# Weight decoder of the layer-0 MLP: piece width doubled to 512 columns, scratch buffers merged or made single, and the split between the two phases rescaled

A Trainium2 kernel in raw Bass, reviewed for correctness before it was run.

## The reference

~~~python
import numpy as np
import jax
import jax.numpy as jnp
def _softmax(x, axis=-1):
    return jax.nn.softmax(x, axis=axis)
def _gelu(x):
    return jax.nn.gelu(x, approximate=True)
def _silu(x):
    return jax.nn.silu(x)
def _sigmoid(x):
    return jax.nn.sigmoid(x)
def _layernorm(x, axis=-1, eps=1e-05):
    m = jnp.mean(x, axis=axis, keepdims=True)
    v = jnp.var(x, axis=axis, keepdims=True)
    return (x - m) / jnp.sqrt(v + eps)
def _scatter_add(tgt, idx, src, axis=0):
    return tgt.at[idx].add(src)
def _segment_sum(src, seg, n):
    return jax.ops.segment_sum(src, seg, n)
kernel_name = 'mk_seq_preln_d2_jaxref_r8_33eab3'
def setup_inputs(seed: int=0):
    np.random.seed(seed)
    _w = jnp.asarray
    def _L0_attn_setup():
        import jax, jax.numpy as jnp
        import numpy as np
        D_MODEL = 256
        N_HEADS = 16
        D_HEAD = D_MODEL // N_HEADS
        B, S = (2, 256)
        EPS = 1e-05
        def _mhsa(X, ln_g, ln_b, Wq, bq, Wk, bk, Wv, bv, Wo, bo):
            n_ctx = X.shape[-2]
            mu = jnp.mean(X, axis=-1, keepdims=True)
            var = jnp.mean(jnp.square(X - mu), axis=-1, keepdims=True)
            Xn = (X - mu) * jax.lax.rsqrt(var + EPS) * ln_g + ln_b
            def split_heads(t):
                return t.reshape(t.shape[:-1] + (N_HEADS, D_HEAD)).swapaxes(-2, -3)
            Q = split_heads(Xn @ Wq + bq)
            K = split_heads(Xn @ Wk + bk)
            V = split_heads(Xn @ Wv + bv)
            scores = jnp.einsum('bhqd,bhkd->bhqk', Q, K) / jnp.sqrt(jnp.float32(D_HEAD))
            causal = jnp.tril(jnp.ones((n_ctx, n_ctx), dtype=bool))
            scores = jnp.where(causal, scores, jnp.float32(-jnp.inf))
            A = jax.nn.softmax(scores, axis=-1)
            AV = jnp.einsum('bhqk,bhkd->bhqd', A, V)
            AV = AV.swapaxes(-2, -3).reshape(X.shape[:-1] + (D_MODEL,))
            return AV @ Wo + bo
        key = jax.random.key(seed)
        ks = jax.random.split(key, 10)
        sd = 1.0 / np.sqrt(D_MODEL)
        inp = {'X': jax.random.normal(ks[0], (B, S, D_MODEL), dtype=jnp.float32), 'ln_g': jnp.ones((D_MODEL,), jnp.float32), 'ln_b': jnp.zeros((D_MODEL,), jnp.float32), 'Wq': jax.random.uniform(ks[1], (D_MODEL, D_MODEL), jnp.float32, -sd, sd), 'bq': jax.random.uniform(ks[2], (D_MODEL,), jnp.float32, -sd, sd), 'Wk': jax.random.uniform(ks[3], (D_MODEL, D_MODEL), jnp.float32, -sd, sd), 'bk': jax.random.uniform(ks[4], (D_MODEL,), jnp.float32, -sd, sd), 'Wv': jax.random.uniform(ks[5], (D_MODEL, D_MODEL), jnp.float32, -sd, sd), 'bv': jax.random.uniform(ks[6], (D_MODEL,), jnp.float32, -sd, sd), 'Wo': jax.random.uniform(ks[7], (D_MODEL, D_MODEL), jnp.float32, -sd, sd), 'bo': jax.random.uniform(ks[8], (D_MODEL,), jnp.float32, -sd, sd)}
        return inp
    _L0_attn_in = _L0_attn_setup()
    def _L0_ffn_setup():
        import jax, jax.numpy as jnp
        import numpy as np
        BLOCK_SIZE = 32
        HIDDEN_SIZE = 256
        MLP_DIM = 2048
        NVFP4_LUT = jnp.array([0.0, 0.5, 1.0, 1.5, 2.0, 3.0, 4.0, 6.0, 0.0, -0.5, -1.0, -1.5, -2.0, -3.0, -4.0, -6.0], dtype=jnp.float32)
        def dequant_nvfp4(W_packed, scales, block=BLOCK_SIZE):
            N = W_packed.shape[0]
            low = W_packed & 15
            high = W_packed >> 4 & 15
            idx = jnp.stack([low, high], axis=-1).reshape(N, -1)
            vals = NVFP4_LUT[idx]
            K = vals.shape[1]
            vals = vals.reshape(N, K // block, block) * scales[:, :, None]
            return vals.reshape(N, K)
        key = jax.random.key(seed)
        ks = jax.random.split(key, 7)
        x = jax.random.normal(ks[0], (4, 32, HIDDEN_SIZE), dtype=jnp.float32)
        gate_W_packed = jax.random.randint(ks[1], (MLP_DIM, HIDDEN_SIZE // 2), 0, 32, dtype=jnp.int32)
        gate_scales = jax.random.uniform(ks[2], (MLP_DIM, HIDDEN_SIZE // BLOCK_SIZE), dtype=jnp.float32) * 0.1 + 0.001
        up_W_packed = jax.random.randint(ks[3], (MLP_DIM, HIDDEN_SIZE // 2), 0, 32, dtype=jnp.int32)
        up_scales = jax.random.uniform(ks[4], (MLP_DIM, HIDDEN_SIZE // BLOCK_SIZE), dtype=jnp.float32) * 0.1 + 0.001
        down_W_packed = jax.random.randint(ks[5], (HIDDEN_SIZE, MLP_DIM // 2), 0, 32, dtype=jnp.int32)
        down_scales = jax.random.uniform(ks[6], (HIDDEN_SIZE, MLP_DIM // BLOCK_SIZE), dtype=jnp.float32) * 0.1 + 0.001
        return {'x': x, 'gate_W_packed': gate_W_packed, 'gate_scales': gate_scales, 'up_W_packed': up_W_packed, 'up_scales': up_scales, 'down_W_packed': down_W_packed, 'down_scales': down_scales}
    _L0_ffn_in = _L0_ffn_setup()
    def _L1_attn_setup():
        import jax, jax.numpy as jnp
        import numpy as np
        IN_FEATURES = 256
        HEAD_NUM = 64
        D = IN_FEATURES // HEAD_NUM
        SCALE = float(np.sqrt(D))
        key = jax.random.key(seed)
        ks = jax.random.split(key, 9)
        F = IN_FEATURES
        x = jax.random.normal(ks[0], (4, 128, F), dtype=jnp.float32)
        w = lambda k: jax.random.normal(k, (F, F), dtype=jnp.float32) * 0.02
        b = lambda k: jax.random.normal(k, (F,), dtype=jnp.float32) * 0.01
        return {'x': x, 'Wq': w(ks[1]), 'bq': b(ks[2]), 'Wk': w(ks[3]), 'bk': b(ks[4]), 'Wv': w(ks[5]), 'bv': b(ks[6]), 'Wo': w(ks[7]), 'bo': b(ks[8])}
    _L1_attn_in = _L1_attn_setup()
    def _L1_ffn_setup():
        import jax, jax.numpy as jnp
        import numpy as np
        HIDDEN = 256
        FFN = 176
        N_EXPERTS = 64
        TOP_K = 6
        N_SHARED = 2
        SHARED_FFN = FFN * N_SHARED
        ROUTED_SCALING = 1.0
        EPS = 1e-20
        def _moe_forward(x, gate_w, w_gate_up, w_down, ws_gate_up, ws_down):
            T = x.shape[0]
            logits = jnp.einsum('th,eh->te', x.astype(jnp.float32), gate_w.astype(jnp.float32))
            scores = jax.nn.softmax(logits, axis=-1)
            topk_w, topk_ids = jax.lax.top_k(scores, TOP_K)
            topk_w = topk_w / (jnp.sum(topk_w, axis=-1, keepdims=True) + EPS)
            topk_w = topk_w * ROUTED_SCALING
            comb = jnp.zeros((T, N_EXPERTS), dtype=x.dtype)
            comb = comb.at[jnp.arange(T)[:, None], topk_ids].add(topk_w.astype(x.dtype))
            gu = jnp.einsum('th,efh->tef', x, w_gate_up)
            g, u = (gu[..., :FFN], gu[..., FFN:])
            act = jax.nn.silu(g) * u
            act = act * comb[:, :, None]
            routed = jnp.einsum('tef,ehf->th', act, w_down)
            sgu = jnp.einsum('th,fh->tf', x, ws_gate_up)
            sg, su = (sgu[..., :SHARED_FFN], sgu[..., SHARED_FFN:])
            shared = jnp.einsum('tf,hf->th', jax.nn.silu(sg) * su, ws_down)
            return routed + shared
        key = jax.random.key(seed)
        k0, k1, k2, k3, k4, k5 = jax.random.split(key, 6)
        hidden_states = jax.random.normal(k0, (1, 32, HIDDEN), dtype=jnp.float32)
        gate_w = jax.random.normal(k1, (N_EXPERTS, HIDDEN), dtype=jnp.float32) * 0.05
        w_gate_up = jax.random.normal(k2, (N_EXPERTS, 2 * FFN, HIDDEN), dtype=jnp.float32) * 0.02
        w_down = jax.random.normal(k3, (N_EXPERTS, HIDDEN, FFN), dtype=jnp.float32) * 0.02
        ws_gate_up = jax.random.normal(k4, (2 * SHARED_FFN, HIDDEN), dtype=jnp.float32) * 0.02
        ws_down = jax.random.normal(k5, (HIDDEN, SHARED_FFN), dtype=jnp.float32) * 0.02
        return {'hidden_states': hidden_states, 'gate_w': gate_w, 'w_gate_up': w_gate_up, 'w_down': w_down, 'ws_gate_up': ws_gate_up, 'ws_down': ws_down}
    _L1_ffn_in = _L1_ffn_setup()
    _d = {'L0_attn_X': _L0_attn_in['X'], 'L0_attn_ln_g': _L0_attn_in['ln_g'], 'L0_attn_ln_b': _L0_attn_in['ln_b'], 'L0_attn_Wq': _L0_attn_in['Wq'], 'L0_attn_bq': _L0_attn_in['bq'], 'L0_attn_Wk': _L0_attn_in['Wk'], 'L0_attn_bk': _L0_attn_in['bk'], 'L0_attn_Wv': _L0_attn_in['Wv'], 'L0_attn_bv': _L0_attn_in['bv'], 'L0_attn_Wo': _L0_attn_in['Wo'], 'L0_attn_bo': _L0_attn_in['bo'], 'L0_ffn_gate_W_packed': _L0_ffn_in['gate_W_packed'], 'L0_ffn_gate_scales': _L0_ffn_in['gate_scales'], 'L0_ffn_up_W_packed': _L0_ffn_in['up_W_packed'], 'L0_ffn_up_scales': _L0_ffn_in['up_scales'], 'L0_ffn_down_W_packed': _L0_ffn_in['down_W_packed'], 'L0_ffn_down_scales': _L0_ffn_in['down_scales'], 'L1_attn_Wq': _L1_attn_in['Wq'], 'L1_attn_bq': _L1_attn_in['bq'], 'L1_attn_Wk': _L1_attn_in['Wk'], 'L1_attn_bk': _L1_attn_in['bk'], 'L1_attn_Wv': _L1_attn_in['Wv'], 'L1_attn_bv': _L1_attn_in['bv'], 'L1_attn_Wo': _L1_attn_in['Wo'], 'L1_attn_bo': _L1_attn_in['bo'], 'L1_ffn_gate_w': _L1_ffn_in['gate_w'], 'L1_ffn_w_gate_up': _L1_ffn_in['w_gate_up'], 'L1_ffn_w_down': _L1_ffn_in['w_down'], 'L1_ffn_ws_gate_up': _L1_ffn_in['ws_gate_up'], 'L1_ffn_ws_down': _L1_ffn_in['ws_down']}
    _x0 = _d['L0_attn_X']
    _d['L0_attn_X'] = jax.random.normal(jax.random.fold_in(jax.random.key(seed), 1), (4, 512, 256), dtype=_x0.dtype)
    del _x0
    return _d
def reference(L0_attn_X, L0_attn_ln_g, L0_attn_ln_b, L0_attn_Wq, L0_attn_bq, L0_attn_Wk, L0_attn_bk, L0_attn_Wv, L0_attn_bv, L0_attn_Wo, L0_attn_bo, L0_ffn_gate_W_packed, L0_ffn_gate_scales, L0_ffn_up_W_packed, L0_ffn_up_scales, L0_ffn_down_W_packed, L0_ffn_down_scales, L1_attn_Wq, L1_attn_bq, L1_attn_Wk, L1_attn_bk, L1_attn_Wv, L1_attn_bv, L1_attn_Wo, L1_attn_bo, L1_ffn_gate_w, L1_ffn_w_gate_up, L1_ffn_w_down, L1_ffn_ws_gate_up, L1_ffn_ws_down):
    def _L0_attn_ref(X, ln_g, ln_b, Wq, bq, Wk, bk, Wv, bv, Wo, bo):
        import jax, jax.numpy as jnp
        import numpy as np
        D_MODEL = 256
        N_HEADS = 16
        D_HEAD = D_MODEL // N_HEADS
        B, S = (2, 256)
        EPS = 1e-05
        def _mhsa(X, ln_g, ln_b, Wq, bq, Wk, bk, Wv, bv, Wo, bo):
            n_ctx = X.shape[-2]
            mu = jnp.mean(X, axis=-1, keepdims=True)
            var = jnp.mean(jnp.square(X - mu), axis=-1, keepdims=True)
            Xn = (X - mu) * jax.lax.rsqrt(var + EPS) * ln_g + ln_b
            def split_heads(t):
                return t.reshape(t.shape[:-1] + (N_HEADS, D_HEAD)).swapaxes(-2, -3)
            Q = split_heads(Xn @ Wq + bq)
            K = split_heads(Xn @ Wk + bk)
            V = split_heads(Xn @ Wv + bv)
            scores = jnp.einsum('bhqd,bhkd->bhqk', Q, K) / jnp.sqrt(jnp.float32(D_HEAD))
            causal = jnp.tril(jnp.ones((n_ctx, n_ctx), dtype=bool))
            scores = jnp.where(causal, scores, jnp.float32(-jnp.inf))
            A = jax.nn.softmax(scores, axis=-1)
            AV = jnp.einsum('bhqk,bhkd->bhqd', A, V)
            AV = AV.swapaxes(-2, -3).reshape(X.shape[:-1] + (D_MODEL,))
            return AV @ Wo + bo
        return _mhsa(X, ln_g, ln_b, Wq, bq, Wk, bk, Wv, bv, Wo, bo)
    def _L0_ffn_ref(x, gate_W_packed, gate_scales, up_W_packed, up_scales, down_W_packed, down_scales):
        import jax, jax.numpy as jnp
        import numpy as np
        BLOCK_SIZE = 32
        HIDDEN_SIZE = 256
        MLP_DIM = 2048
        NVFP4_LUT = jnp.array([0.0, 0.5, 1.0, 1.5, 2.0, 3.0, 4.0, 6.0, 0.0, -0.5, -1.0, -1.5, -2.0, -3.0, -4.0, -6.0], dtype=jnp.float32)
        def dequant_nvfp4(W_packed, scales, block=BLOCK_SIZE):
            N = W_packed.shape[0]
            low = W_packed & 15
            high = W_packed >> 4 & 15
            idx = jnp.stack([low, high], axis=-1).reshape(N, -1)
            vals = NVFP4_LUT[idx]
            K = vals.shape[1]
            vals = vals.reshape(N, K // block, block) * scales[:, :, None]
            return vals.reshape(N, K)
        B, S, H = x.shape
        xt = x.reshape(B * S, H)
        Wg = dequant_nvfp4(gate_W_packed, gate_scales)
        Wu = dequant_nvfp4(up_W_packed, up_scales)
        Wd = dequant_nvfp4(down_W_packed, down_scales)
        gate = jnp.einsum('th,nh->tn', xt, Wg)
        up = jnp.einsum('th,nh->tn', xt, Wu)
        gelu = jnp.tanh(0.7978845608028654 * (gate + 0.044715 * gate ** 3)) * gate * 0.5 + gate * 0.5
        inter = gelu * up
        out = jnp.einsum('tn,hn->th', inter, Wd)
        return out.reshape(B, S, H)
    def _L1_attn_ref(x, Wq, bq, Wk, bk, Wv, bv, Wo, bo):
        import jax, jax.numpy as jnp
        import numpy as np
        IN_FEATURES = 256
        HEAD_NUM = 64
        D = IN_FEATURES // HEAD_NUM
        SCALE = float(np.sqrt(D))
        B, S, F = x.shape
        d = D
        h = F // d
        q = x @ Wq + bq
        k = x @ Wk + bk
        v = x @ Wv + bv
        def to_heads(t):
            return t.reshape(B, S, d, h).transpose(0, 2, 1, 3)
        q, k, v = (to_heads(q), to_heads(k), to_heads(v))
        scores = jnp.einsum('bdsh,bdth->bdst', q, k) / SCALE
        weights = jax.nn.softmax(scores, axis=-1)
        feats = jnp.einsum('bdst,bdth->bdsh', weights, v)
        feats = feats.transpose(0, 2, 1, 3).reshape(B, S, F)
        return feats @ Wo + bo
    def _L1_ffn_ref(hidden_states, gate_w, w_gate_up, w_down, ws_gate_up, ws_down):
        import jax, jax.numpy as jnp
        import numpy as np
        HIDDEN = 256
        FFN = 176
        N_EXPERTS = 64
        TOP_K = 6
        N_SHARED = 2
        SHARED_FFN = FFN * N_SHARED
        ROUTED_SCALING = 1.0
        EPS = 1e-20
        def _moe_forward(x, gate_w, w_gate_up, w_down, ws_gate_up, ws_down):
            T = x.shape[0]
            logits = jnp.einsum('th,eh->te', x.astype(jnp.float32), gate_w.astype(jnp.float32))
            scores = jax.nn.softmax(logits, axis=-1)
            topk_w, topk_ids = jax.lax.top_k(scores, TOP_K)
            topk_w = topk_w / (jnp.sum(topk_w, axis=-1, keepdims=True) + EPS)
            topk_w = topk_w * ROUTED_SCALING
            comb = jnp.zeros((T, N_EXPERTS), dtype=x.dtype)
            comb = comb.at[jnp.arange(T)[:, None], topk_ids].add(topk_w.astype(x.dtype))
            gu = jnp.einsum('th,efh->tef', x, w_gate_up)
            g, u = (gu[..., :FFN], gu[..., FFN:])
            act = jax.nn.silu(g) * u
            act = act * comb[:, :, None]
            routed = jnp.einsum('tef,ehf->th', act, w_down)
            sgu = jnp.einsum('th,fh->tf', x, ws_gate_up)
            sg, su = (sgu[..., :SHARED_FFN], sgu[..., SHARED_FFN:])
            shared = jnp.einsum('tf,hf->th', jax.nn.silu(sg) * su, ws_down)
            return routed + shared
        B, S, H = hidden_states.shape
        x = hidden_states.reshape(-1, H)
        out = _moe_forward(x, gate_w, w_gate_up, w_down, ws_gate_up, ws_down)
        return out.reshape(B, S, H)
    x = L0_attn_X
    x = x + _L0_attn_ref(_layernorm(x, axis=-1), L0_attn_ln_g, L0_attn_ln_b, L0_attn_Wq, L0_attn_bq, L0_attn_Wk, L0_attn_bk, L0_attn_Wv, L0_attn_bv, L0_attn_Wo, L0_attn_bo)
    x = x + _L0_ffn_ref(_layernorm(x, axis=-1), L0_ffn_gate_W_packed, L0_ffn_gate_scales, L0_ffn_up_W_packed, L0_ffn_up_scales, L0_ffn_down_W_packed, L0_ffn_down_scales)
    x = x + _L1_attn_ref(_layernorm(x, axis=-1), L1_attn_Wq, L1_attn_bq, L1_attn_Wk, L1_attn_bk, L1_attn_Wv, L1_attn_bv, L1_attn_Wo, L1_attn_bo)
    x = x + _L1_ffn_ref(_layernorm(x, axis=-1), L1_ffn_gate_w, L1_ffn_w_gate_up, L1_ffn_w_down, L1_ffn_ws_gate_up, L1_ffn_ws_down)
    return x
_drawn_inputs = setup_inputs
def setup_inputs(seed=0):
    import zlib
    import numpy as np
    out = dict(_drawn_inputs(seed))
    spreads = {'L0_attn_ln_g': (1.0, 0.6), 'L0_attn_ln_b': (0.0, 0.1)}
    factors = {'L0_attn_bq': 8.0,
     'L0_attn_bk': 64.0,
     'L1_attn_Wq': 8.0,
     'L1_attn_bq': 8.0,
     'L1_attn_Wk': 8.0,
     'L1_attn_bk': 64.0,
     'L1_attn_Wv': 8.0,
     'L1_attn_bv': 22.056,
     'L1_attn_Wo': 8.0,
     'L1_attn_bo': 61.878,
     'L1_ffn_gate_w': 8.0,
     'L1_ffn_w_gate_up': 8.0,
     'L1_ffn_w_down': 8.0,
     'L1_ffn_ws_gate_up': 8.0,
     'L1_ffn_ws_down': 8.0}
    for name, (base, spread) in spreads.items():
        noise = np.random.default_rng([zlib.crc32(name.encode()), seed]).standard_normal(out[name].shape)
        drawn = base * np.exp(spread * noise) if base else spread * noise
        out[name] = jnp.asarray(drawn.astype(out[name].dtype))
    for name, factor in factors.items():
        out[name] = (out[name] * factor).astype(out[name].dtype)
    return out
~~~

## The kernel before

This version passed the check below.

Parts that the change does not touch are left out, as marked.

~~~python
from contextlib import ExitStack
import numpy as np
import concourse.bass as bass
from concourse import mybir
F32 = mybir.dt.float32
F32R = mybir.dt.float32r
BF16 = mybir.dt.bfloat16
I32 = mybir.dt.int32
U32 = mybir.dt.uint32
ALU = mybir.AluOpType
ACT = mybir.ActivationFunctionType
AX_X = mybir.AxisListType.X
P = 128
D = 256
T = 2048
S = 512
B = T // S
CT = 4
CHUNK = CT * P
NCH = T // CHUNK
KD = D // P
NTT = T // P
LN_EPS = 1e-5
NEG = -1e30
class Scope:
    def __init__(self, nc, ctx, tag):
        self.nc, self.ctx, self.tag = nc, ctx, tag
    def sbuf(self, name, shape, dt=F32):
        return self.ctx.enter_context(self.nc.sbuf_tensor(f"{self.tag}_{name}", shape, dt))
    def psum(self, name, shape, dt=F32):
        return self.ctx.enter_context(self.nc.psum_tensor(f"{self.tag}_{name}", shape, dt))
    def sem(self, name):
        return self.ctx.enter_context(self.nc.semaphore(f"{self.tag}_{name}"))
# ... lines 34 to 63 left out
class NormStats:
# ... lines 65 to 77 left out
    def on_vector(self, dve, tile, turn=0):
# ... lines 79 to 83 left out
        dve.drain()
        dve.tensor_scalar(self.var[:, :], self.mv[:, :, 1], LN_EPS, None, ALU.add)
        dve.drain()
        dve.reciprocal(self.inv[:, :], self.var[:, :]).then_inc(self.inv_done, 1)
# ... lines 88 to 101 left out
def project_qkv(nc, tag, x_sb, ident, w, affine, q_dram, k_dram, v_dram, heads, pitch):
    hd = D // heads
    with ExitStack() as ctx:
        s = Scope(nc, ctx, tag)
        ns = NormStats(s)
        ns2 = NormStats(s, tag="2") if affine else None
        wt = [s.sbuf(f"w{n}", [P, KD, D]) for n in "qkv"]
        bqk = s.sbuf("bqk", [P, 2, KD])
        bv = s.sbuf("bv", [P, D])
        xo = s.sbuf("xo", [P, CT, D]) if affine else None
        x1 = s.sbuf("x1", [P, CT, D]) if affine else None
        gb = s.sbuf("gb", [P, 2, D]) if affine else None
        xn = s.sbuf("xn", [P, CT, D])
        xt = s.sbuf("xt", [P, KD, CHUNK])
# ... lines 116 to 137 left out
        NQ = 2 * KD
# ... lines 139 to 168 left out
        def _(dve):
# ... lines 170 to 191 left out
            def body(c, more):
# ... lines 193 to 201 left out
                for b in range(2):
                    dve.wait_ge(v_done, c * 2 + b + 1)
                    dve.tensor_tensor(v4[:, 2 * b:2 * b + 2, :, 0:hd],
                                      ps_v[:, b, :, :].rearrange("p i (h c) -> p i h c", c=hd),
                                      bv[:, :].rearrange("p (h c) -> p h c", c=hd).unsqueeze(1)
                                      .to_broadcast([P, 2, heads, hd]), ALU.add).then_inc(v_written, 1)
            norm(0)
            dve.wait_ge(qk_weights_loaded, 16 * 4)
# ... lines 210 to 213 left out
        def _(act):
# ... lines 215 to 218 left out
            def copy_xt(c):
                act.wait_ge(transposed, c + 1)
                wait(act, v_done, c * 2)
                act.activation(xt[:, :, :], ps_t[:, :, :], ACT.Copy).then_inc(xt_ready, 1)
            def body(c, more):
                if more:
# ... lines 225 to 268 left out
UNITS = 16
UF = 64
SLOTS = 4
NEG_ROW = 96
# ... lines 273 to 283 left out
def attention(nc, tag, ident, ident_bf, mask_q, q_dram, k_dram, v_dram, att_dram,
# ... lines 285 to 292 left out
    with ExitStack() as ctx:
# ... lines 294 to 307 left out
        ps_tr = s.psum("ps_tr", [P, S])
        zero_rows_set = [[None, s.sem(f"k_zero_rows_set{z}")] for z in range(SLOTS)]
        stack_set = [[s.sem(f"{n}_stack_set{z}") for n in "qk"] for z in range(SLOTS)]
        qk_loaded = [s.sem(f"qk_loaded{z}") for z in range(SLOTS)]
# ... lines 312 to 350 left out
        def _(sp):
            def load(u):
                z = u.slot
                b, g = u.n // 4, u.n % 4
                for a, both in enumerate(parts):
                    for dram, stack, blocks in ((q_dram, qs, both[0]), (k_dram, ks, both[1])):
                        for row, half in blocks:
                            src = dram[half][bass.ds(g * UF, UF), bass.ds(b * S, S)]
# ... lines 359 to 510 left out
        def _(act):
# ... lines 512 to 520 left out
            def copy_output(u):
# ... lines 522 to 524 left out
                wait(act, o_turned, u.n)
                act.activation(osb[:, :], ps_o[:, :], ACT.Copy).then_inc(o_copied, 1)
            def copy_maxima(u):
                if not u.exists():
# ... lines 529 to 531 left out
                if w.exists():
                    act.wait_ge(neg_loaded[w.slot], (w.turn + 1) * 32)
                act.activation(neg_t[:, :], ps_tr[0:2 * nt, 0:P], ACT.Copy).then_inc(neg_copied, 1)
            def body(u):
                v = u.plus(-1)
# ... lines 537 to 545 left out
        def _(dve):
# ... lines 547 to 555 left out
            def split_maxima(u):
# ... lines 557 to 559 left out
                wait(dve, neg_turned, u.n)
                dve.tensor_scalar(neg[:, 0, :], mx[:, :, :].rearrange("p h i -> p (h i)"), -1.0, None, ALU.mult)
                dve.drain()
                dve.scalar_tensor_tensor(out=neg[:, 1, :], in0=mx[:, :, :].rearrange("p h i -> p (h i)"), scalar=-1.0, in1=neg[:, 0, :],
                                         op0=ALU.mult, op1=ALU.subtract).then_inc(neg_ready, 1)
                dve.drain()
            def normalize(u):
# ... lines 567 to 573 left out
                dve.tensor_tensor(att[:, :, :].rearrange("p i (h c) -> p i h c", c=hd), out[:, :, :, 0:hd],
                                  rsum[:, :, :, :].to_broadcast([P, CT, hu, hd]), ALU.mult).then_inc(normalized, 1)
            def body(u):
                maxima(u, 3)
# ... lines 578 to 584 left out
PARTS_64 = [(((0, 0), (64, 1)), ((0, 0), (64, 0))), (((0, 0),), ((0, 1),))]
def project_out(nc, tag, x_sb, ident, wo, bo, att_dram, decoder=None, n_decoded=0, xn_all=None):
    with ExitStack() as ctx:
        s = Scope(nc, ctx, tag)
        ns = NormStats(s) if xn_all is not None else None
        w = s.sbuf("w", [P, KD, D])
        b = s.sbuf("b", [P, D])
# ... lines 592 to 648 left out
        def _(act):
            def copy(c):
                act.wait_ge(turned, c + 1)
                wait(act, made, (c - 1) * CT)
                act.activation(att_t[c % 2][:, :, :], ps_t[:, c % 2, :, :], ACT.Copy).then_inc(copied, 1)
            copy(0)
            for n in range(max(NCH, n_decoded)):
# ... lines 656 to 662 left out
        def _(dve):
# ... lines 664 to 680 left out
            for n in range(NCH, n_decoded):
                decoder.look_up(dve, n)
def mlp(nc, tag, x_sb, ident, w_gate, w_up, w_down, sizes, func, xn_all=None, on_sync=None, on_gpsimd=None,
        on_vector=None, decoder=None, n_decoded=0, first=None, split=False):
    nm = len(sizes)
    starts = [sum(sizes[:m]) for m in range(nm)]
    with ExitStack() as ctx:
        s = Scope(nc, ctx, tag)
        ns = NormStats(s) if xn_all is None else None
        xn = s.sbuf("xn", [P, CT, D])
        xt = s.sbuf("xt", [P, KD, CHUNK], F32R if split else F32)
        xt_low = s.sbuf("xt_low", [P, KD, CHUNK], F32R) if split else None
        gs = s.sbuf("gs", [P, 2, CHUNK])
        inner = s.sbuf("inner", [P, nm, CHUNK])
# ... lines 695 to 709 left out
        def decoding(c, m):
            if not (decoder and isinstance(c, int) and c == 0):
                return None
            left = decoder.n - n_decoded
            return n_decoded + m * left // nm if m * left // nm > (m - 1) * left // nm else None
        def await_decoded(c, n):
            if decoder and isinstance(c, int) and c == 0:
# ... lines 717 to 723 left out
        def _(dve):
            def norm(c):
# ... lines 726 to 728 left out
                for i in range(CT):
                    tile = bass.ds(c * CT + i, 1)
                    if xn_all is not None:
                        dve.tensor_scalar(xn[:, i:i + 1, :], xn_all[:, tile, :], 1.0, None, ALU.mult)\
                            .then_inc(normed, 1)
                        continue
# ... lines 735 to 741 left out
            def body(c, more):
                for m in range(nm):
                    r = sizes[m]
                    n = decoding(c, m)
                    if n is not None:
                        decoder.look_up(dve, n)
                    dve.wait_ge(acted, c * nm + m + 1)
# ... lines 749 to 759 left out
                for i in range(CT):
                    dve.wait_ge(made, c * CT + i + 1)
                    tile = x_sb[:, bass.ds(c * CT + i, 1), :]
                    dve.tensor_tensor(tile, tile, ps_y[:, i % 2, 0:D].unsqueeze(1), ALU.add).then_inc(added, 1)
            norm(0)
            low_part(0)
            if on_vector:
                on_vector(dve, 0)
            chunks(dve, body)
        @block.scalar
        def _(act):
            def copy_xt(c):
                act.wait_ge(turned, c + 1)
                wait(act, up_done, c * nm)
                act.activation(xt[:, :, :], ps_t[:, :, :], ACT.Copy).then_inc(xt_ready, 1)
            def body(c, more):
                for m in range(nm):
                    r = sizes[m]
                    if ns and more and m == nm - 1:
                        ns.on_scalar(act, c + 1)
                    n = decoding(c, m)
                    if n is not None:
                        decoder.convert(act, n)
                    act.wait_ge(gate_done, c * nm + m + 1)
                    wait(act, gated, c * nm + m - 1)
                    act.activation(gs[0:r, m % 2, :], ps_g[0:r, m % 2, :], func).then_inc(acted, 1)
                if more:
                    copy_xt(c + 1)
            if ns:
                ns.on_scalar(act)
            copy_xt(0)
            chunks(act, body)
        @block.tensor
        def _(pe):
            def turn(c):
                pe.wait_ge(normed, c * CT + CT)
                wait(pe, low_ready, c)
                for k in range(KD):
                    for i in range(CT):
                        ins = pe.transpose(ps_t[:, k, i * P:(i + 1) * P], xn[:, i, k::KD], ident[:, :])
                ins.then_inc(turned, 1)
            def body(c, more):
                pe.wait_ge(low_ready, c + 1)
                for m in range(nm):
                    r = sizes[m]
                    cols = slice(starts[m], starts[m] + r)
                    wait(pe, decoder and decoder.low_done, await_decoded(c, first(m) if first else 0))
                    for w, ps, freed, done in ((w_gate, ps_g, acted, gate_done), (w_up, ps_u, gated, up_done)):
                        wait(pe, freed, c * nm + m - 1)
                        products = [(w[0], xt), (w[0], xt_low), (w[1], xt)] if split else [(w, xt)]
                        products = [(a[:, k, cols], b[:, k, :]) for k in range(KD) for a, b in products]
                        for n, (a, b) in enumerate(products):
                            ins = pe.matmul(ps[0:r, m % 2, :], a, b, start=n == 0, stop=n == len(products) - 1)
                        ins.then_inc(done, 1)
                if more:
                    turn(c + 1)
                wait(pe, decoder and decoder.multiplied, await_decoded(c, decoder.n if decoder else 0))
                pe.wait_ge(gated, c * nm + nm)
                for i in range(CT):
                    wait(pe, added, c * CT + i - 1)
                    for m in range(nm):
                        r = sizes[m]
                        ins = pe.matmul(ps_y[:, i % 2, 0:D], inner[0:r, m, i * P:(i + 1) * P], w_down(m),
                                        start=m == 0, stop=m == nm - 1)
                    ins.then_inc(made, 1)
            turn(0)
            chunks(pe, body)
PIECE = 256
TABLE = 0xC8643210 - (1 << 32)
class Decoder:
    def __init__(self, s, codes, scales, out, order):
        self.codes, self.scales, self.out, self.order = codes, scales, out, order
        self.n = len(order)
        self.code = [s.sbuf(f"code{z}", [P, PIECE], I32) for z in range(2)]
        self.scale = [s.sbuf(f"scale{z}", [P, PIECE]) for z in range(2)]
        self.half = [s.sbuf(f"half{z}", [P, PIECE]) for z in range(2)]
        self.table = s.sbuf("table", [P, 1], I32)
        self.shift = s.sbuf("shift", [P, 2, PIECE], I32)
        self.found = s.sbuf("found", [P, 2, PIECE], I32)
        self.product = s.sbuf("product", [P, 2, PIECE])
        self.mag = [s.sbuf(f"mag{z}", [P, 2, PIECE], I32) for z in range(2)]
        self.magf = [s.sbuf(f"magf{z}", [P, 2, PIECE]) for z in range(2)]
        self.sign = s.sbuf("sign", [P, 2, PIECE], I32)
        self.signed = [s.sbuf(f"signed{z}", [P, 2, PIECE], I32) for z in range(2)]
        self.loaded = [s.sem(f"loaded{z}") for z in range(2)]
        self.halved = s.sem("halved")
        self.read = s.sem("read")
        self.converted = s.sem("converted")
        self.multiplied = s.sem("multiplied")
        self.high_done = s.sem("high_done")
        self.low_done = s.sem("low_done")
    def place(self, n):
        w, part = self.order[n]
        return w, slice(part * PIECE, (part + 1) * PIECE)
    def is_pair(self, n):
        return isinstance(self.out[self.order[n][0]], tuple)
    def pairs_before(self, n):
        return sum(self.is_pair(i) for i in range(n))
    def load(self, sp, n):
        z, (w, cols) = n % 2, self.place(n)
        wait(sp, self.read, n - 1)
        sp.dma_start(self.code[z][:, :], self.codes[w][:, cols]).then_inc(self.loaded[z], 16)
        sp.dma_start(self.scale[z][:, :], self.scales[w][:, cols].unsqueeze(1).to_broadcast([8, 16, PIECE]))\
            .then_inc(self.loaded[z], 16)
    def set_table(self, dve):
        dve.memset(self.table[:, :], TABLE)
        dve.drain()
    def look_up(self, dve, n):
        z = n % 2
        code, half, both = self.code[z], self.half[z], [P, 2, PIECE]
        dve.wait_ge(self.loaded[z], 32 * (n // 2 + 1))
        dve.tensor_scalar(self.shift[:, 0, :], code[:, :], 7, 2, ALU.bitwise_and, ALU.logical_shift_left)
        dve.tensor_scalar(self.shift[:, 1, :], code[:, :], 2, 28, ALU.logical_shift_right, ALU.bitwise_and)
        dve.tensor_scalar(self.sign[:, 0, :], code[:, :], 8, 28, ALU.bitwise_and, ALU.logical_shift_left)
        dve.tensor_scalar(self.sign[:, 1, :], code[:, :], 128, 24, ALU.bitwise_and, ALU.logical_shift_left)
        dve.drain()
        dve.tensor_tensor(self.found[:, :, :], self.table[:, :].unsqueeze(1).to_broadcast(both), self.shift[:, :, :],
                          ALU.logical_shift_right)
        dve.wait_ge(self.halved, n + 1)
        wait(dve, self.multiplied, n - 1)
        dve.tensor_tensor(self.signed[z][:, :, :], self.sign[:, :, :],
                          half[:, :].bitcast(I32).unsqueeze(1).to_broadcast(both), ALU.bitwise_xor)
        dve.drain()
        dve.tensor_scalar(self.mag[z][:, :, :], self.found[:, :, :], 15, None, ALU.bitwise_and).then_inc(self.read, 1)
    def convert(self, act, n):
        z = n % 2
        act.wait_ge(self.loaded[z], 32 * (n // 2 + 1))
        wait(act, self.read, n - 1)
        act.mul(self.half[z][:, :], self.scale[z][:, :], 0.5).then_inc(self.halved, 1)
        if n and self.is_pair(n - 1):
            w, cols = self.place(n - 1)
            act.wait_ge(self.multiplied, n)
            act.activation(self.out[w][0][:, :, cols], self.product[:, :, :], ACT.Copy).then_inc(self.high_done, 1)
        act.wait_ge(self.read, n + 1)
        wait(act, self.multiplied, n - 1)
        act.activation(self.magf[z][:, :, :], self.mag[z][:, :, :], ACT.Copy).then_inc(self.converted, 1)
    def multiply(self, pool, n):
        z, (w, cols) = n % 2, self.place(n)
        if n and self.is_pair(n - 1):
            w1, cols1 = self.place(n - 1)
            done = self.pairs_before(n)
            pool.wait_ge(self.high_done, done)
            pool.tensor_tensor(self.out[w1][1][:, :, cols1], self.product[:, :, :],
                               self.out[w1][0][:, :, cols1].bitcast(F32), ALU.subtract).then_inc(self.low_done, 1)
            pool.wait_ge(self.low_done, done)
        pool.wait_ge(self.converted, n + 1)
        out = self.product[:, :, :] if self.is_pair(n) else self.out[w][:, :, cols]
        pool.tensor_tensor(out, self.magf[z][:, :, :], self.signed[z][:, :, :].bitcast(F32),
                           ALU.mult).then_inc(self.multiplied, 1)
NE = 64
TOP = 6
FE = 176
FEP = FE // 2
FPAD = 96
NTILE = (T * TOP - NE) // P + NE
NSLOT = NTILE * P
TOP_EPS = 1e-20
def route(nc, tag, ident, gate_w, xn_all, weights, chosen, slot, expert_dram, load_shared):
    with ExitStack() as ctx:
        s = Scope(nc, ctx, tag)
        gw = s.sbuf("gw", [P, KD, NE])
        xt = s.sbuf("xt", [P, 2, KD, P])
        logits = s.sbuf("logits", [P, NTT, NE])
        top = s.sbuf("top", [P, NTT, 8])
        row = s.sbuf("row", [P, NTT, 1])
        row2 = s.sbuf("row2", [P, NTT, 1])
        shifted = s.sbuf("shifted", [P, NTT, NE])
        exps = s.sbuf("exps", [P, NTT, NE])
        scores = s.sbuf("scores", [P, NTT, NE])
        idx = s.sbuf("idx", [P, NTT, 8], U32)
        idxf = s.sbuf("idxf", [P, NTT, 8], BF16)
        mask = [s.sbuf(f"mask{z}", [P, NTT, NE], BF16) for z in range(2)]
        mask_bf = s.sbuf("mask_bf", [P, NTT, NE], BF16)
        before = s.sbuf("before", [P, P], BF16)
        ones = s.sbuf("ones", [P, P], BF16)
        count = s.sbuf("count", [P, NE], I32)
        tiles_i = s.sbuf("tiles_i", [P, NE], I32)
        tiles = s.sbuf("tiles", [P, NE])
        incl = [s.sbuf(f"incl{z}", [P, NE]) for z in range(2)]
        start = s.sbuf("start", [P, NE])
        iota_e = s.sbuf("iota_e", [P, NE], BF16)
        iota_t = s.sbuf("iota_t", [P, 2])
        passed = s.sbuf("passed", [P, 2, NE])
        owner = s.sbuf("owner", [P, 2, 1])
        owner_i = s.sbuf("owner_i", [P, 2], I32)
        ps_t = s.psum("ps_t", [P, 2, S])
        ps_l = s.psum("ps_l", [P, 2, S])
        ps_pos = s.psum("ps_pos", [P, 2, NTT // 2, NE])
        ps_n = s.psum("ps_n", [P, S])
        gw_loaded = s.sem("gw_loaded")
        shared_loaded = s.sem("shared_loaded")
        filled = s.sem("filled")
        shaped = s.sem("shaped")
        turned = s.sem("turned")
        xt_ready = s.sem("xt_ready")
        logits_done = s.sem("logits_done")
        logits_copied = s.sem("logits_copied")
        shifted_done = s.sem("shifted_done")
        exps_done = s.sem("exps_done")
        mask_done = s.sem("mask_done")
        placed = s.sem("placed")
        owned = s.sem("owned")
        owner_stored = s.sem("owner_stored")
        block = ctx.enter_context(nc.Block())
        @block.sync
        def _(sp):
            sp.dma_start(gw[:, :, :], gate_w.rearrange("(p k) n -> p k n", k=KD)).then_inc(gw_loaded, 16)
            n = load_shared(sp, shared_loaded)
            sp.wait_ge(owned, 1)
            sp.dma_start(expert_dram.rearrange("(p j) -> p j", p=P), owner_i[:, :]).then_inc(owner_stored, 16)
            sp.wait_ge(owner_stored, 16)
            sp.wait_ge(shared_loaded, n)
        @block.gpsimd
# ... lines 973 to 982 left out
        def _(act):
            for i in range(NTT):
# ... lines 985 to 987 left out
                act.activation(xt[:, i % 2, :, :], ps_t[:, i % 2, 0:KD * P].rearrange("p (k t) -> p k t", k=KD),
                               ACT.Copy).then_inc(xt_ready, 1)
            act.wait_ge(shifted_done, 1)
            act.activation(exps[:, :, :], shifted[:, :, :], ACT.Exp).then_inc(exps_done, 1)
# ... lines 992 to 1022 left out
        def _(dve):
# ... lines 1024 to 1029 left out
            dve.drain()
            dve.tensor_tensor(shifted[:, :, :], logits[:, :, :], row[:, :, :].to_broadcast(full), ALU.subtract)\
                .then_inc(shifted_done, 1)
            dve.wait_ge(exps_done, 1)
# ... lines 1034 to 1036 left out
            dve.drain()
            dve.tensor_tensor(scores[:, :, :], exps[:, :, :], row2[:, :, :].to_broadcast(full), ALU.mult)
            dve.drain()
            for i in range(NTT):
# ... lines 1041 to 1046 left out
            dve.tensor_copy(idxf[:, :, :], idx[:, :, :])
            dve.tensor_scalar(row2[:, :, :], row[:, :, :], TOP_EPS, None, ALU.add)
            dve.drain()
            dve.reciprocal(row[:, :, :], row2[:, :, :])
            dve.wait_ge(shaped, 3)
            for k in range(TOP):
                dve.tensor_tensor(chosen[:, k, :, :], iota_e[:, :].unsqueeze(1).to_broadcast(full),
                                  idxf[:, :, k:k + 1].to_broadcast(full), ALU.is_equal)
            dve.drain()
            dve.tensor_tensor(weights[:, :, :], top[:, :, 0:TOP], row[:, :, :].to_broadcast([P, NTT, TOP]), ALU.mult)
            dve.tensor_tensor(mask[0][:, :, :], chosen[:, 0, :, :], chosen[:, 1, :, :], ALU.add)
            for k in range(2, TOP):
# ... lines 1059 to 1062 left out
            dve.wait_ge(placed, 1)
            dve.tensor_scalar(count[:, :], ps_n[:, 0:NE], float(P - 1), None, ALU.add)
            dve.drain()
            dve.tensor_scalar(tiles_i[:, :], count[:, :], P.bit_length() - 1, None, ALU.logical_shift_right)
            dve.drain()
            dve.tensor_copy(tiles[:, :], tiles_i[:, :])
# ... lines 1069 to 1078 left out
            dve.tensor_tensor(incl[1 - z][:, :], last[:, :], tiles[:, :], ALU.subtract)
            dve.tensor_tensor(passed[:, :, :], last[:, :].unsqueeze(1).to_broadcast([P, 2, NE]),
                              iota_t[:, :].unsqueeze(2).to_broadcast([P, 2, NE]), ALU.is_le)
            dve.drain()
            dve.tensor_scalar(start[:, :], incl[1 - z][:, :], float(P), None, ALU.mult)
            dve.tensor_reduce(owner[:, :, :], passed[:, :, :], AX_X, ALU.add)
            dve.drain()
            dve.tensor_scalar(owner_i[:, :], owner[:, :, 0], float(NE - 1), None, ALU.min).then_inc(owned, 1)
            half = NTT // 2
            for b in range(2):
                dve.tensor_tensor(slot[:, b * half:(b + 1) * half, :], ps_pos[:, b, :, :],
                                  start[:, :].unsqueeze(1).to_broadcast([P, half, NE]), ALU.add)
class Scatter:
    def __init__(self, s, xn_all, chosen, slot, slots, sorted_dram):
# ... lines 1093 to 1097 left out
    def pick(self, dve, c):
        tiles = bass.ds(c * CT, CT)
        dve.tensor_tensor(self.picked[:, :, :, :], self.chosen[:, :, tiles, :],
                          self.slot[:, tiles, :].unsqueeze(1).to_broadcast([P, TOP, CT, NE]), ALU.mult)
        dve.drain()
        dve.tensor_reduce(self.slot_f[:, :, :, :], self.picked[:, :, :, :], AX_X, ALU.add)
        dve.drain()
        dve.tensor_copy(self.slots[:, :, tiles], self.slot_f[:, :, :, 0]).then_inc(self.slots_ready, 1)
    def send(self, pool):
        for i in range(NTT):
            if i % CT == 0:
                pool.wait_ge(self.slots_ready, i // CT + 1)
            for k in range(TOP):
                pool.indirect_dma_start(out=self.dram[:, :],
                                        out_offset=bass.IndirectOffsetOnAxis(ap=self.slots[:, k, i:i + 1], axis=0),
                                        in_=self.xn_all[:, i, :], in_offset=None).then_inc(self.scattered, 16)
        pool.wait_ge(self.scattered, 16 * TOP * NTT)
ZERO = 1024
# ... lines 1116 to 1130 left out
def experts(nc, tag, ident, w1, w2, expert_dram, sorted_dram, out_dram):
    R = 6
    G = 3
    with ExitStack() as ctx:
        s = Scope(nc, ctx, tag)
        cells = [s.sbuf(f"cells{z}", [1, G], I32) for z in range(R // G)]
        x = [s.sbuf(f"x{z}", [P, D]) for z in range(R)]
        wgu = [s.sbuf(f"wgu{z}", [P, KD, 2 * FE]) for z in range(R)]
# ... lines 1139 to 1174 left out
        TURNS = NTILE // R
# ... lines 1176 to 1184 left out
        def _(sp):
# ... lines 1186 to 1198 left out
            def load_cells(u):
                sp.dma_start(cells[u.slot // G][:, :], expert_dram[bass.ds(u.n, G)].unsqueeze(0))\
                    .then_inc(cells_loaded[u.slot // G], 16)
            def step(u, first, more=True):
# ... lines 1203 to 1262 left out
        def _(act):
            def copy_x(u):
# ... lines 1265 to 1267 left out
                if u.plus(-G).exists():
                    act.wait_ge(gu_done, u.n - G + 1)
                act.activation(xt[:, u.bank, :, :], ps_x[:, 0:KD * P].rearrange("p (k t) -> p k t", k=KD), ACT.Copy)\
                    .then_inc(xt_ready, 1)
            def gate(u):
# ... lines 1273 to 1330 left out
def gather_add(nc, tag, x_sb, weights, slots, out_dram, y_dram):
    R = 6
    with ExitStack() as ctx:
# ... lines 1334 to 1337 left out
        stored = s.sem("stored")
        block = ctx.enter_context(nc.Block())
        @block.gpsimd
        def _(pool):
            for i in range(NTT):
                for k in range(TOP):
                    n = i * TOP + k
                    if n >= R:
                        pool.wait_ge(added, n - R + 1)
                    pool.indirect_dma_start(out=got[n % R][:, :], out_offset=None, in_=out_dram[:, :],
                                            in_offset=bass.IndirectOffsetOnAxis(ap=slots[:, k, i:i + 1], axis=0))\
                        .then_inc(gathered[n % R], 16)
        @block.vector
        def _(dve):
            for i in range(NTT):
                for k in range(TOP):
                    n = i * TOP + k
                    dve.wait_ge(gathered[n % R], 16 * (n // R + 1))
                    if n:
                        dve.wait_ge(added, n)
                    dve.scalar_tensor_tensor(out=x_sb[:, i, :], in0=got[n % R][:, :], scalar=weights[:, i, k:k + 1],
                                             in1=x_sb[:, i, :], op0=ALU.mult, op1=ALU.add).then_inc(added, 1)
        @block.sync
        def _(sp):
            for c in range(NCH):
                sp.wait_ge(added, (c + 1) * CT * TOP)
                sp.dma_start(y_dram[c].rearrange("(i p) d -> p i d", p=P), x_sb[:, c * CT:(c + 1) * CT, :])\
                    .then_inc(stored, 16)
            sp.wait_ge(stored, 16 * NCH)
def moe(nc, ctx, x_sb, xn_all, ident, gate_w, w1, w2, ws_gate_up, ws_down, sorted_dram, y_dram):
    FS = ws_down.shape[0]
    sizes = [P, P, FS - 2 * P]
    s = Scope(nc, ctx, "moe")
    weights = s.sbuf("weights", [P, NTT, TOP])
    slots = s.sbuf("slots", [P, TOP, NTT], U32)
    sgu = s.sbuf("sgu", [P, KD, 2 * FS])
    sd = s.sbuf("sd", [P, len(sizes), D])
    chosen = s.sbuf("chosen", [P, TOP, NTT, NE], BF16)
    slot = s.sbuf("slot", [P, NTT, NE])
    scatter = Scatter(s, xn_all, chosen, slot, slots, sorted_dram)
    expert_dram = nc.dram_tensor("tile_expert", [2 * P], I32, kind="Internal").ap()
    out_dram = nc.dram_tensor("y_sorted", [NSLOT, D], F32, kind="Internal").ap()
    def load_shared(sp, loaded):
        sp.dma_start(sgu[:, :, :], ws_gate_up.rearrange("(p k) f -> p k f", k=KD)).then_inc(loaded, 16)
        for m, r in enumerate(sizes):
            sp.dma_start(sd[0:r, m, :], ws_down[m * P:m * P + r, :]).then_inc(loaded, 16)
        return 16 * (1 + len(sizes))
    route(nc, "route", ident, gate_w, xn_all, weights, chosen, slot, expert_dram, load_shared)
    mlp(nc, "shared", x_sb, ident, sgu[:, :, 0:FS], sgu[:, :, FS:2 * FS], lambda m: sd[0:sizes[m], m, :], sizes, ACT.Silu,
        xn_all=xn_all, on_gpsimd=scatter.send, on_vector=scatter.pick)
    experts(nc, "experts", ident, w1, w2, expert_dram, sorted_dram, out_dram)
    gather_add(nc, "combine", x_sb, weights, slots, out_dram, y_dram)
MLP = 2048
BLOCK = 32
SCALE_1 = 0.5
def decoded_mlp(nc, x_sb, ident, wo, bo, att_dram, codes, scales, sorted_dram):
    with ExitStack() as ctx:
        s = Scope(nc, ctx, "mlp_w")
        w_gate, w_up = (tuple(s.sbuf(n + part, [P, KD, MLP], F32R) for part in ("_high", "_low"))
                        for n in ("gate", "up"))
        w_down = s.sbuf("down", [P, KD, MLP])
        order = [(w, n) for n in range(MLP // PIECE) for w in (0, 1)] + [(2, n) for n in range(MLP // PIECE)]
        decoder = Decoder(s, codes, scales, [w_gate, w_up, w_down], order)
        zeros = ZeroFill(s, sorted_dram)
        xn_all = s.sbuf("xn_all", [P, NTT, D])
        beside_projection = 8
        project_out(nc, "out0", x_sb, ident, wo, bo, att_dram, decoder, beside_projection)
        def on_sync(sp):
            for n in range(beside_projection, decoder.n):
                decoder.load(sp, n)
            zeros.store(sp)
        def on_gpsimd(pool):
            zeros.set(pool)
            for n in range(beside_projection, decoder.n):
                decoder.multiply(pool, n)
        mlp(nc, "mlp", x_sb, ident, w_gate, w_up, lambda m: w_down[:, m % 2, m // 2 * D:(m // 2 + 1) * D],
            [P] * (MLP // P), ACT.Gelu_apprx_tanh, on_sync=on_sync, on_gpsimd=on_gpsimd,
            decoder=decoder, n_decoded=beside_projection, first=lambda m: 2 * (m * P // PIECE + 1), split=True)
def program(nc, a, y):
    with ExitStack() as ctx:
        s = Scope(nc, ctx, "all")
        x_sb = s.sbuf("x", [P, NTT, D])
        ident = s.sbuf("ident", [P, P])
        ident_bf = s.sbuf("ident_bf", [P, P], BF16)
        mask_q = s.sbuf("mask_q", [P, P], BF16)
        q_dram = nc.dram_tensor("q_parts", [2, D, T], F32, kind="Internal").ap()
        k_dram = nc.dram_tensor("k_parts", [2, D, T], F32, kind="Internal").ap()
        att_dram = nc.dram_tensor("att", [T, D], F32, kind="Internal").ap()
        first_sem = nc.free_semaphores[0]
        sorted_dram = nc.dram_tensor("x_sorted", [NSLOT, D], F32, kind="Internal").ap()
        make_constants(nc, a["L0_attn_X"], x_sb, ident, ident_bf, mask_q)
        for layer, heads, pitch, causal, parts in ((0, 16, 32, True, PARTS_16), (1, 4, 66, False, PARTS_64)):
            w = {n: a[f"L{layer}_attn_{n}"] for n in ("Wq", "bq", "Wk", "bk", "Wv", "bv", "Wo", "bo")}
            affine = (a["L0_attn_ln_g"], a["L0_attn_ln_b"]) if layer == 0 else None
            v_dram = nc.dram_tensor(f"v{layer}", [T, heads * pitch], F32, kind="Internal").ap()
            scale = (D // heads) ** -0.5 if layer == 0 else SCALE_1
            project_qkv(nc, f"qkv{layer}", x_sb, ident, w, affine, q_dram, k_dram, v_dram, heads, pitch)
            attention(nc, f"att{layer}", ident, ident_bf, mask_q, q_dram, k_dram, v_dram, att_dram,
                      heads, pitch, causal, parts, scale)
            if layer == 1:
                xn_all = s.sbuf("xn_all", [P, NTT, D])
                project_out(nc, "out1", x_sb, ident, w["Wo"], w["bo"], att_dram, xn_all=xn_all)
            else:
                decoded_mlp(nc, x_sb, ident, w["Wo"], w["bo"], att_dram, a["codes"], a["scales"], sorted_dram)
                nc.all_engine_barrier(sems_to_clear=range(first_sem, nc.free_semaphores[0]))
        moe(nc, ctx, x_sb, xn_all, ident, a["L1_ffn_gate_w"], a["L1_ffn_w_gate_up"], a["L1_ffn_w_down"],
            a["L1_ffn_ws_gate_up"], a["L1_ffn_ws_down"], sorted_dram, y)
def by_parity(m):
    r = m.shape[0]
    return m.reshape(r, MLP // D, P, 2).transpose(0, 1, 3, 2).reshape(r, MLP)
def kernel(**inputs):
    import concourse.bacc as bacc
    from concourse.bass_utils import run_bass_kernel_spmd
    inp = {n: np.asarray(v) for n, v in inputs.items()}
    arrays = {}
    for n in ("L0_attn_X", "L0_attn_ln_g", "L0_attn_ln_b"):
        arrays[n] = inp[n]
    for layer in (0, 1):
        for n in ("Wq", "Wk", "Wv", "Wo", "bv", "bo"):
            arrays[f"L{layer}_attn_{n}"] = inp[f"L{layer}_attn_{n}"]
        for n in ("bq", "bk"):
            arrays[f"L{layer}_attn_{n}"] = inp[f"L{layer}_attn_{n}"].reshape(KD, P).T
    g, u, d = (inp[f"L0_ffn_{n}_W_packed"] for n in ("gate", "up", "down"))
    gs, us, ds = (inp[f"L0_ffn_{n}_scales"] for n in ("gate", "up", "down"))
    nt = MLP // D
    arrays["codes"] = np.stack([by_parity(g.T), by_parity(u.T),
                                d.T.reshape(nt, P, D).transpose(1, 0, 2).reshape(P, MLP)])
    arrays["scales"] = np.stack([by_parity(gs.T), by_parity(us.T),
                                 ds.T.reshape(nt, D // BLOCK, D).transpose(1, 0, 2).reshape(D // BLOCK, MLP)])
    arrays["L1_ffn_gate_w"] = inp["L1_ffn_gate_w"].T
    arrays["L1_ffn_w_gate_up"] = inp["L1_ffn_w_gate_up"].transpose(0, 2, 1)
# ... lines 1469 to 1473 left out
    aps = {n: nc.dram_tensor(n, v.shape, mybir.dt.from_np(v.dtype), kind="ExternalInput").ap()
           for n, v in arrays.items()}
    y = nc.dram_tensor("y", inp["L0_attn_X"].shape, F32, kind="ExternalOutput").ap()
# ... lines 1477 to 1480 left out
~~~

## The change

The decoder unpacks the 4-bit gate, up and down weights in column pieces, with Vector, Scalar and GpSimd each doing one stage. The change doubles the piece from 256 to 512 columns, so 12 pieces replace 24 and the fixed cost per instruction and per semaphore is paid half as often. To make room in SBUF, `found` is folded into `shift`, `mag` and `magf` become single buffers, and the waits are tightened to match. Four pieces instead of eight are now decoded beside the output projection, which is the same number of columns.

~~~diff
--- before.py
+++ after.py
@@ -823,9 +823,9 @@
                                         start=m == 0, stop=m == nm - 1)
                     ins.then_inc(made, 1)
             turn(0)
             chunks(pe, body)
-PIECE = 256
+PIECE = 512
 TABLE = 0xC8643210 - (1 << 32)
 class Decoder:
     def __init__(self, s, codes, scales, out, order):
         self.codes, self.scales, self.out, self.order = codes, scales, out, order
@@ -834,12 +834,11 @@
         self.scale = [s.sbuf(f"scale{z}", [P, PIECE]) for z in range(2)]
         self.half = [s.sbuf(f"half{z}", [P, PIECE]) for z in range(2)]
         self.table = s.sbuf("table", [P, 1], I32)
         self.shift = s.sbuf("shift", [P, 2, PIECE], I32)
-        self.found = s.sbuf("found", [P, 2, PIECE], I32)
         self.product = s.sbuf("product", [P, 2, PIECE])
-        self.mag = [s.sbuf(f"mag{z}", [P, 2, PIECE], I32) for z in range(2)]
-        self.magf = [s.sbuf(f"magf{z}", [P, 2, PIECE]) for z in range(2)]
+        self.mag = s.sbuf("mag", [P, 2, PIECE], I32)
+        self.magf = s.sbuf("magf", [P, 2, PIECE])
         self.sign = s.sbuf("sign", [P, 2, PIECE], I32)
         self.signed = [s.sbuf(f"signed{z}", [P, 2, PIECE], I32) for z in range(2)]
         self.loaded = [s.sem(f"loaded{z}") for z in range(2)]
         self.halved = s.sem("halved")
@@ -872,16 +871,17 @@
         dve.tensor_scalar(self.shift[:, 1, :], code[:, :], 2, 28, ALU.logical_shift_right, ALU.bitwise_and)
         dve.tensor_scalar(self.sign[:, 0, :], code[:, :], 8, 28, ALU.bitwise_and, ALU.logical_shift_left)
         dve.tensor_scalar(self.sign[:, 1, :], code[:, :], 128, 24, ALU.bitwise_and, ALU.logical_shift_left)
         dve.drain()
-        dve.tensor_tensor(self.found[:, :, :], self.table[:, :].unsqueeze(1).to_broadcast(both), self.shift[:, :, :],
+        dve.tensor_tensor(self.shift[:, :, :], self.table[:, :].unsqueeze(1).to_broadcast(both), self.shift[:, :, :],
                           ALU.logical_shift_right)
         dve.wait_ge(self.halved, n + 1)
         wait(dve, self.multiplied, n - 1)
         dve.tensor_tensor(self.signed[z][:, :, :], self.sign[:, :, :],
                           half[:, :].bitcast(I32).unsqueeze(1).to_broadcast(both), ALU.bitwise_xor)
         dve.drain()
-        dve.tensor_scalar(self.mag[z][:, :, :], self.found[:, :, :], 15, None, ALU.bitwise_and).then_inc(self.read, 1)
+        wait(dve, self.converted, n)
+        dve.tensor_scalar(self.mag[:, :, :], self.shift[:, :, :], 15, None, ALU.bitwise_and).then_inc(self.read, 1)
     def convert(self, act, n):
         z = n % 2
         act.wait_ge(self.loaded[z], 32 * (n // 2 + 1))
         wait(act, self.read, n - 1)
@@ -890,10 +890,10 @@
             w, cols = self.place(n - 1)
             act.wait_ge(self.multiplied, n)
             act.activation(self.out[w][0][:, :, cols], self.product[:, :, :], ACT.Copy).then_inc(self.high_done, 1)
         act.wait_ge(self.read, n + 1)
-        wait(act, self.multiplied, n - 1)
-        act.activation(self.magf[z][:, :, :], self.mag[z][:, :, :], ACT.Copy).then_inc(self.converted, 1)
+        wait(act, self.multiplied, n)
+        act.activation(self.magf[:, :, :], self.mag[:, :, :], ACT.Copy).then_inc(self.converted, 1)
     def multiply(self, pool, n):
         z, (w, cols) = n % 2, self.place(n)
         if n and self.is_pair(n - 1):
             w1, cols1 = self.place(n - 1)
@@ -903,9 +903,9 @@
                                self.out[w1][0][:, :, cols1].bitcast(F32), ALU.subtract).then_inc(self.low_done, 1)
             pool.wait_ge(self.low_done, done)
         pool.wait_ge(self.converted, n + 1)
         out = self.product[:, :, :] if self.is_pair(n) else self.out[w][:, :, cols]
-        pool.tensor_tensor(out, self.magf[z][:, :, :], self.signed[z][:, :, :].bitcast(F32),
+        pool.tensor_tensor(out, self.magf[:, :, :], self.signed[z][:, :, :].bitcast(F32),
                            ALU.mult).then_inc(self.multiplied, 1)
 NE = 64
 TOP = 6
 FE = 176
@@ -1399,9 +1399,9 @@
         order = [(w, n) for n in range(MLP // PIECE) for w in (0, 1)] + [(2, n) for n in range(MLP // PIECE)]
         decoder = Decoder(s, codes, scales, [w_gate, w_up, w_down], order)
         zeros = ZeroFill(s, sorted_dram)
         xn_all = s.sbuf("xn_all", [P, NTT, D])
-        beside_projection = 8
+        beside_projection = 4
         project_out(nc, "out0", x_sb, ident, wo, bo, att_dram, decoder, beside_projection)
         def on_sync(sp):
             for n in range(beside_projection, decoder.n):
                 decoder.load(sp, n)
~~~

## The check

The check is the build for the chip, then a run in the instruction-level simulator with its race detector on. The run must end, and the outputs must be finite and agree with the reference within bounds. The ways it can end:

A. it passes
B. a data race: two accesses to the same memory (SBUF, PSUM or DRAM) that nothing orders, a PSUM bank conflict among them
C. a semaphore race: a wait that different increments can meet, or an increment or clear that is not ordered with a wait and can change what the wait sees
D. deadlock or hang: instructions wait on each other for ever, whether the build finds the cycle, the simulator stops, or the run times out
E. NaN or inf turns up in an output or on the way
F. wrong values: finite, but they differ from the reference by more than the check allows
G. a read of memory that was never written or still holds another tile's data, or an access out of bounds
H. the build refuses the kernel: no space, an operand or instruction that the hardware rules do not allow, or a check of the builder such as low-precision accumulation
I. the chip stops the program with an error

## The review, before the run

**SBUF space.**
- The decoder takes, per partition, `code` 4, `scale` 4, `half` 4, `shift` 4, `product` 4, `mag` 4, `magf` 4, `sign` 4 and `signed` 8 KiB. That is 40 KiB against 26 before.
- The peak is inside `mlp`: globals 17, weights 80, decoder 40, zero fill about 4 (its class is not shown), the unused `xn_all` 16, and `xn`, `xt`, `xt_low`, `gs` and `inner` 48. The sum is about 205 KiB plus small statistics.
- The Trainium skill's "SBUF — State Buffer" page leaves about 208 KiB after the descriptor scratch. It fits, with under 3 KiB to spare. Widening without the three cuts would need about 217 KiB.

**`mag`, now single.**
- Vector writes piece n after `wait(dve, self.converted, n)`, so Scalar's copy of piece n-1 has finished reading.
- Scalar reads after `act.wait_ge(self.read, n + 1)`. Ordered both ways.

**`magf`, now single.**
- Scalar writes after `wait(act, self.multiplied, n)`, so GpSimd's multiply n-1 has read it.
- GpSimd reads after `converted >= n + 1`. Ordered both ways.

**`signed[z]`, `half[z]`, `code[z]`, `scale[z]`.** These stay double, with the old waits at n-1, which remain right for a period of two.

**`product`.** The order multiply, high copy (`high_done`), subtract, then `pool.wait_ge(self.low_done, done)` is untouched.

**Deadlock.**
- Look-up n waits for `converted >= n`. It already waited for `halved >= n + 1`, which Scalar issues after convert n-1, so no new edge closes a cycle.
- The stronger `multiplied >= n` was already required whenever piece n-1 is a pair. For n = 9 to 11, multiply n-1 needs only convert n-1 and earlier work.

**Counts.**
- `order` has 8 pairs and 4 down pieces. `project_out` takes 0 to 3.
- In `mlp`, `left` is 8 and `nm` is 16, so `decoding` yields 4 + m/2 at even m: pieces 4 to 11, each once.
- `first(m)` becomes 2·(m//4 + 1). Tile m = 4 needs `low_done` 4, which multiply 4 gives after convert 4 at m = 0. Tile m = 12 needs 8, given by multiply 8 after convert 8 at m = 8. Tensor never waits on a later Scalar step.
- The down product waits for `multiplied` 12, the exact total.
- With `n_decoded` equal to `NCH`, the tail loop in `project_out` is empty.

**Layout and numerics.** `by_parity` works in blocks of `D`, independent of `PIECE`. Each piece is a contiguous column slice, and 2048/512 is whole. The arithmetic is the same bit for bit. The in-place table shift uses one identical access pattern for input and output, after a drain.

**Least trusted place: `shift`.**
- The final `dve.tensor_scalar(self.mag..., self.shift...)` now reads `shift`, and the next look-up's first instruction overwrites it. There is no drain between them inside `look_up`. Before, that read was of `found`, whose next write came after a drain.
- In `mlp` this is closed: Vector waits for `acted >= m + 1`, which Scalar raises after convert n has waited for `read >= n + 1`.
- In `project_out` the visible semaphores do not clearly close it. `loaded` for piece n covers only `read >= n - 1`, and the `halved` wait comes after the `shift` writes.
- The write-after-read then rests on Vector's in-order queue, or on a drain in the bias and residual code, which is not shown. That code adds a bias and a product into the same tile, so a drain per chunk is likely.
- The hazard that the Trainium skill's "VectorE: DVE Perf Modes" page measures is read-after-write. An in-order stream should not overwrite elements already read. However, the author's own `pool.wait_ge(self.low_done, done)` guards the same pattern on GpSimd, so a strict race detector might object.

**Other checks.** No new semaphore has two incrementers. No buffer is read before its first write. PSUM use is unchanged.

Chances: A 0.60, B 0.24, C 0.02, D 0.03, E 0.01, F 0.02, G 0.01, H 0.06, I 0.01.

Forecast: A.

## The result

The version failed with a data race.

~~~text
RaceCondition: Single-core race (core 0)
WRITE(mlp_w_shift) without proper synchronization with prior op READ(mlp_w_shift) which is DVE instruction #434, but this WRITE is only synchronized with DVE instructions through #433.
Prior Instruction I-4039 : DVE TensorScalarPtr out=[dt.int32@mlp_w_mag_set:[[1024, 128], [1, 1024]]] in=[dt.int32@mlp_w_shift_set:[[1024, 128], [1, 1024]], 15] op0=AluOpType.bitwise_and reverse0=False op1=AluOpType.bypass reverse1=False apply_transpose=False is_tensor_scalar_addr=False is_scalar_tensor_tensor=False is_tensor_tensor_scan=False negate_second_output=False  update:S[mlp_w_read]++1
Current Instruction I-4053 : DVE TensorScalarPtr wait:S[mlp_w_loaded1]>=32 out=[dt.int32@mlp_w_shift_set:[[1024, 128], [1, 512]]] in=[dt.int32@mlp_w_code1_set:[[512, 128], [1, 512]], 7, 2] op0=AluOpType.bitwise_and reverse0=False op1=AluOpType.logical_shift_left reverse1=False apply_transpose=False is_tensor_scalar_addr=False is_scalar_tensor_tensor=False is_tensor_tensor_scan=False negate_second_output=False 
~~~

## The repair

A later version passed the same check. Against the failing version:

~~~diff
--- before.py
+++ after.py
@@ -860,18 +860,19 @@
         sp.dma_start(self.code[z][:, :], self.codes[w][:, cols]).then_inc(self.loaded[z], 16)
         sp.dma_start(self.scale[z][:, :], self.scales[w][:, cols].unsqueeze(1).to_broadcast([8, 16, PIECE]))\
             .then_inc(self.loaded[z], 16)
     def set_table(self, dve):
         dve.memset(self.table[:, :], TABLE)
         dve.drain()
     def look_up(self, dve, n):
         z = n % 2
         code, half, both = self.code[z], self.half[z], [P, 2, PIECE]
+        wait(dve, self.read, n)
         dve.wait_ge(self.loaded[z], 32 * (n // 2 + 1))
         dve.tensor_scalar(self.shift[:, 0, :], code[:, :], 7, 2, ALU.bitwise_and, ALU.logical_shift_left)
         dve.tensor_scalar(self.shift[:, 1, :], code[:, :], 2, 28, ALU.logical_shift_right, ALU.bitwise_and)
         dve.tensor_scalar(self.sign[:, 0, :], code[:, :], 8, 28, ALU.bitwise_and, ALU.logical_shift_left)
         dve.tensor_scalar(self.sign[:, 1, :], code[:, :], 128, 24, ALU.bitwise_and, ALU.logical_shift_left)
         dve.drain()
         dve.tensor_tensor(self.shift[:, :, :], self.table[:, :].unsqueeze(1).to_broadcast(both), self.shift[:, :, :],
                           ALU.logical_shift_right)
         dve.wait_ge(self.halved, n + 1)
~~~

## Why

**The fault.** The change folds `found` into `shift`, and one buffer now has two lives in each look-up.

Before, the last instruction of `look_up` read `self.found`. The next look-up wrote `found` only after its own four `tensor_scalar` instructions and a `dve.drain()`. That drain ordered the read before the write.

`shift` was last read by the table lookup. A drain followed that read inside the same look-up, so the next look-up could write `shift` at once.

After the change, the last instruction reads `shift`, and it stands after the last drain of the look-up:

`dve.tensor_scalar(self.mag[:, :, :], self.shift[:, :, :], 15, None, ALU.bitwise_and).then_inc(self.read, 1)`

The next look-up begins by writing the same buffer, before its own drain:

`dve.tensor_scalar(self.shift[:, 0, :], code[:, :], 7, 2, ...)`

**The message, counted out.**
- The writer I-4053 waits for `mlp_w_loaded1` at 32. In `32 * (n // 2 + 1)` with z = 1, only n = 1 gives 32, so it is the first instruction of `look_up(1)`.
- The earlier reader I-4039, Vector instruction #434, writes `mag` from `shift` with 15. Only `look_up(0)` has run by then, so it is the last instruction of `look_up(0)`.
- The write is ordered "only" through #433. This fits the drain in `look_up(0)`, which stands just before the `mag` instruction and cannot cover it.

The wait that I-4053 carries does not help. `load(1)` is gated by `wait(sp, self.read, n - 1)`, which is `read` at 0, so `loaded1` says nothing about the `mag` instruction. For n = 2 and n = 3 the load waits for `read` at 1 and 2, always one look-up short.

The waits that would imply the order come too late. `halved >= n + 1` implies that convert n-1 saw `read >= n`, and `converted >= n` implies the same. Both stand after the writes to `shift`.

**The repair.** It is one line, at the head of `look_up`:

`wait(dve, self.read, n)`

`read` rises once per look-up, on the `mag` instruction itself. The value n is reached only when look-up n-1 has finished with `shift`. The write is therefore held behind the completed read.

This is real ordering on the right event, and it covers every n. Vector waits only for its own earlier increment, so the wait cannot deadlock.

**What is not involved.** The repaired version keeps the wider piece, the single `mag` and `magf`, both tightened waits and `beside_projection = 4`, and it passes. None of these is the fault. By the code, folding `found` into `shift` at the old piece width would race in the same way (not run).

Moving `wait(dve, self.converted, n)` to the head of `look_up` should also order the two, at the price of less overlap (not run).

**Not settled.** The message names one pair, so it does not show whether look-ups 2 and 3 would be reported too. In `mlp`, the `acted` wait appears to close the gap, as the review argues; no run isolates this. Nor does a run show what #433 is, since the message gives only its number.

## On a chip

Nothing shown settles whether a chip would compute wrong numbers. The Trainium skill's "VectorE: DVE Perf Modes" page measures stale data only for a read that follows a write on the same engine, while this is a write that follows a read on one in-order queue. Harm is therefore unproven, and no run on a chip is shown.

## The review in hindsight

The review named the exact pair of instructions, the missing drain, the phase where it matters and why `loaded` and `halved` do not help. It then chose A, with 0.24 on the right letter.

The step that went wrong is "so a drain per chunk is likely", joined to "An in-order stream should not overwrite elements already read". The first assumed that other code would happen to supply the order. The second argues about the engine, while the check includes a race detector, which did not accept queue order alone here.

The visible code pointed the other way. In the old version every reuse of `shift`, `found` and `sign` by the next look-up had a drain between the read and the write, and this change removed that for one buffer without adding anything in its place. `pool.wait_ge(self.low_done, done)` orders a read of `product` before the next write of it on the same engine, which the review itself cited and set aside. No line of `look_up`, before its first write of `shift`, waited for the previous `mag` instruction, so the suspicion was never closed by a quoted line.

## What to carry to other kernels

When two scratch buffers are merged, list again for the merged buffer its last read in one trip and its first write in the next, and find the drain or wait between them. A drain that protected the separate buffers may stand on the wrong side of the new pair. The race detector does not accept program order on one Vector queue as ordering for a write after a read. A wait placed after the first write of the reused buffer does not protect that write.
